# A change to a kernel

A Trainium2 kernel in raw Bass. Each change is traced through the code before it is run; then its result is given, and at the end why.

## The inputs

From the reference program:

~~~python
kernel_name = 'mk_conv_seq_d4_conv_nchw64_578b1a'
~~~

The reference program's inputs, by name, type and shape:

~~~text
x: float32 [4, 64, 64, 64]
L0_conv_dwh_w: float32 [64, 1, 3, 1]
L0_conv_dwh_b: float32 [64]
L0_conv_dww_w: float32 [64, 1, 1, 3]
L0_conv_dww_b: float32 [64]
L0_conv_conv_w: float32 [64, 64, 1, 1]
L0_conv_conv_b: float32 [64]
L0_conv_bn_g: float32 [64]
L0_conv_bn_b: float32 [64]
L0_conv_bn_m: float32 [64]
L0_conv_bn_v: float32 [64]
L0_conv_ln_g: float32 [64]
L0_conv_ln_b: float32 [64]
L0_conv_in_proj_w: float32 [256, 64]
L0_conv_convd_w: float32 [128, 1, 4]
L0_conv_convd_b: float32 [128]
L0_conv_x_proj_w: float32 [36, 128]
L0_conv_dt_proj_w: float32 [128, 4]
L0_conv_dt_proj_b: float32 [128]
L0_conv_A_log: float32 [128, 16]
L0_conv_Dp: float32 [128]
L0_conv_out_proj_w: float32 [64, 128]
L1_conv_hd_w: float32 [96, 64]
L1_conv_hm_in_w: float32 [384, 96]
L1_conv_hm_conv_w: float32 [192, 1, 4]
L1_conv_hm_conv_b: float32 [192]
L1_conv_hm_xproj_w: float32 [198, 192]
L1_conv_hm_dproj_w: float32 [192, 6]
L1_conv_hm_dproj_b: float32 [192]
L1_conv_hm_A_log: float32 [192, 96]
L1_conv_hm_D: float32 [192]
L1_conv_hm_out_w: float32 [96, 192]
L1_conv_hu_w: float32 [64, 96]
L1_conv_hn_gamma: float32 [64]
L1_conv_hn_beta: float32 [64]
L1_conv_hn_mean: float32 [64]
L1_conv_hn_var: float32 [64]
L1_conv_wd_w: float32 [96, 64]
L1_conv_wm_in_w: float32 [384, 96]
L1_conv_wm_conv_w: float32 [192, 1, 4]
L1_conv_wm_conv_b: float32 [192]
L1_conv_wm_xproj_w: float32 [198, 192]
L1_conv_wm_dproj_w: float32 [192, 6]
L1_conv_wm_dproj_b: float32 [192]
L1_conv_wm_A_log: float32 [192, 96]
L1_conv_wm_D: float32 [192]
L1_conv_wm_out_w: float32 [96, 192]
L1_conv_wu_w: float32 [64, 96]
L1_conv_wn_gamma: float32 [64]
L1_conv_wn_beta: float32 [64]
L1_conv_wn_mean: float32 [64]
L1_conv_wn_var: float32 [64]
L2_conv_w1: float32 [32, 64, 3, 3]
L2_conv_b1: float32 [32]
L2_conv_w2: float32 [9, 32, 1, 1]
L2_conv_b2: float32 [9]
L3_conv_in_proj_w: float32 [256, 64]
L3_conv_conv_w: float32 [128, 4]
L3_conv_conv_b: float32 [128]
L3_conv_x_proj_w: float32 [36, 128]
L3_conv_dt_proj_w: float32 [128, 4]
L3_conv_dt_proj_b: float32 [128]
L3_conv_A_log: float32 [128, 16]
L3_conv_D: float32 [128]
L3_conv_out_proj_w: float32 [64, 128]
L3_conv_proj_w: float32 [64, 64]
L3_conv_proj_b: float32 [64]
L3_conv_ln_g: float32 [64]
L3_conv_ln_b: float32 [64]
~~~

## The kernel

This version passes the check below. Parts that the changes do not touch are left out, as marked.

~~~python
from contextlib import ExitStack
import numpy as np
import concourse.bass as bass
from concourse import mybir
F32 = mybir.dt.float32
BF16 = mybir.dt.bfloat16
ALU = mybir.AluOpType
ACT = mybir.ActivationFunctionType
AX_X = mybir.AxisListType.X
B, C, H, W = 4, 64, 64, 64
L = H * W
NT = B * L
TOK = 512
ROWS = TOK // W
# ... lines 15 to 17 left out
HIST = 3
SLOT = HIST + TOK
PADR = 2 * H + 3
PADW = W + 2
# ... lines 22 to 24 left out
DX = 192
NX = 96
RX = 6
EX = 96
JB = DX // 64
SEQ = 64
NSEQ = TOK // SEQ
TB = 2 * SEQ
JQ = DX // 16
# ... lines 34 to 40 left out
        def sb(name, shape):
            return ctx.enter_context(nc.sbuf_tensor("a_" + name, shape, F32))
# ... lines 43 to 53 left out
        ident = sb("ident", [128, 128])
        scale = sb("scale", [128, 1])
# ... lines 56 to 70 left out
        s_img = [sem(f"a_image_loaded{n}") for n in range(4)]
# ... lines 72 to 79 left out
        CHUNKS = [(0, 0, 2 * ROWS + 1), (0, 2 * ROWS + 1, 5 * ROWS + 1), (0, 5 * ROWS + 1, H), (1, 0, H)]
# ... lines 81 to 228 left out
def phase_mamba(nc, sem, ident_in, tag, w, u_s, res_s, out_s, reset, final):
    with ExitStack() as ctx:
        def sb(name, shape, dtype=F32):
            return ctx.enter_context(nc.sbuf_tensor(tag + name, shape, dtype))
# ... lines 233 to 236 left out
        ident = sb("ident", [128, 128])
# ... lines 238 to 269 left out
        sp = sb("softplus", [D, TOK])
# ... lines 271 to 285 left out
        pf = ps("pf", [128, TOK])
# ... lines 287 to 289 left out
        py = ps("py", [128, 2, TOK])
# ... lines 291 to 306 left out
        s_res = [sem(tag + "residual0"), sem(tag + "residual1")]
        s_ready, s_done, s_out = sem(tag + "ready"), sem(tag + "tile_done"), sem(tag + "stored")
# ... lines 309 to 312 left out
        s_bb, s_cb, s_a, s_c = (sem(tag + n) for n in ("b_bcast", "c_bcast", "decay", "c_copied"))
        s_b, s_h, s_g, s_y = (sem(tag + n) for n in ("dbx", "states", "c_times_h", "y_added"))
        s_clear, s_sel = sem(tag + "sel_cleared"), sem(tag + "sel_made")
        s_st, s_yz, s_o = (sem(tag + n) for n in ("state_kept", "gated", "out_proj"))
# ... lines 317 to 325 left out
        with nc.Block() as block:
# ... lines 327 to 574 left out
            def _(pool):
                tt = nc.gpsimd.tensor_tensor
# ... lines 577 to 611 left out
            def _(pe):
# ... lines 613 to 644 left out
                def add(i, p, n):
# ... lines 646 to 696 left out
                for n in range(NS - LAG, NS):
                    add(TILES - 1, 1, n)
# ... lines 699 to 705 stand in the diff
        def ps(name, shape):
            return ctx.enter_context(nc.psum_tensor(tag + name, shape, F32))
        ident = sb("ident", [128, 128])
        tri = sb("tri", [128, TB])
        mask = sb("mask", [128, JB * TB])
# ... lines 711 to 742 left out
        pieces = sb("pieces", [128, 3, JB * TB], BF16)
        bct = sb("bct", [128, 2, 2 * 2 * NX])
        lt = sb("lt", [128, 2, 2 * JQ, TB], BF16)
        cbuf = sb("cbuf", [128, 2, 16, DX])
        rbuf = sb("rbuf", [128, 2, 16, DX])
# ... lines 748 to 757 stand in the diff
        pf = ps("pf", [128, 512])
        s_w, s_prep, s_wps, s_aexp, s_ac = (sem(tag + n) for n in ("weights", "prep_step", "weight_product", "a_exp", "a_step"))
        s_go, s_xt, s_pd = sem(tag + "prepared"), sem(tag + "input"), sem(tag + "pieces_stored")
        s_pad, s_clip, s_asel, s_dec = (sem(tag + n) for n in ("input_cleared", "a_clipped", "a_pieces", "decay_made"))
        s_lt = [sem(tag + "pieces_loaded0"), sem(tag + "pieces_loaded1")]
        s_ff, s_fe = sem(tag + "front_full"), sem(tag + "front_free")
        s_th, s_tz, s_act, s_ln, s_dt, s_sf, s_sfx = (sem(tag + n) for n in ("sig_x", "sig_z", "act_step", "log", "dt",
                                                                            "prefix", "suffix"))
        s_p1, s_rest, s_p2, s_pc = (sem(tag + n) for n in ("piece1", "piece_rest", "piece2", "piece3"))
        s_dx, s_dxt, s_e, s_c, s_r = (sem(tag + n) for n in ("dx", "dx_turned", "exponents", "c_made", "ratio_made"))
        s_x, s_z, s_wd, s_add, s_tr = (sem(tag + n) for n in ("products", "sums", "weighted", "added", "tree"))
# ... lines 769 to 775 stand in the diff
        TURNS = (NT2 - 2) // BODY
        TERM_S = (0, 0, 0, 1, 1, 1, 2, 2)
        TERM_A = (0, 1, 2, 0, 1, 2, 0, 1)
        Y_AT, O_AT, X_AT, DT_AT, BC_AT, Z_AT = 2, 3, 4, 5, 6, 7
        Y_SLOTS = {8: (0, 1), 9: (2, 3), 10: (4,), 11: (5,)}
# ... lines 781 to 791 stand in the diff
            return i >> bits if isinstance(i, int) else (i >> bits).with_bounds(min_val=0, max_val=1)
        def bodies(eng):
            yield 0, 0, 0, True, False
            with eng.Fori(0, TURNS) as m:
                for k in range(1, BODY + 1):
# ... lines 797 to 803 stand in the diff
        inT = raw[0:EX, 128:128 + 2 * DX]
        outw2 = raw[0:EX, 512:512 + 2 * DX].rearrange("e (j g d) -> e j g d", j=JB, g=2)
        upT = raw[0:EX, 1024:1024 + C]
        xpr2 = raw[0:RX, 1280:1280 + 2 * DX].rearrange("r (j g d) -> r j g d", j=JB, g=2)
        dtT = raw[0:RX, 1792:1792 + DX]
# ... lines 809 to 819 left out
        with nc.Block() as block:
            @block.sync
            def _(sp):
                def ld(dst, src):
                    sp.dma_start(dst, src).then_inc(s_w, 16)
                ld(ident[:], ident_in)
                for i in range(8):
                    ld(am[16 * i:16 * i + 16].rearrange("p (m n) -> p m n", n=NX),
                       w["alog"].rearrange("(m d) n -> d m n", d=16))
                for g in range(2):
                    q = slice(64 * g, 64 * g + 64)
                    ld(cols[q], w["cols"].rearrange("(j d) n -> d j n", j=JB))
# ... lines 832 to 838 stand in the diff
                        q = slice(64 * g, 64 * g + 64)
                        src = x_s[:, g * HT * TOK:(g + 1) * HT * TOK].rearrange("c (b h w) -> c b h w", b=2, w=W)
                        if vertical:
                            src = src[:, bass.ds(b2, 1), :, bass.ds(row, NSEQ)].squeeze(1)
                            dst = xt3[q, HIST:HIST + SEQ, half * NSEQ:(half + 1) * NSEQ]
                        else:
                            src = src[:, bass.ds(b2, 1), bass.ds(row, NSEQ), :].squeeze(1)
                            dst = xt3[q, half * NSEQ:(half + 1) * NSEQ, HIST:HIST + SEQ]
                        sp.dma_start(dst, src).then_inc(s_xt, 16)
# ... lines 848 to 870 stand in the diff
                v = nc.vector
                k = [0]
                def step(ins):
                    k[0] += 1
# ... lines 875 to 886 stand in the diff
                step(v.memset(consts[:], 1e-5))
# ... lines 888 to 916 left out
                for j in range(JB):
                    for g in range(2):
                        q = slice(64 * g, 64 * g + 64)
                        v.tensor_copy(wo[q, j, q], pz[q, 0, j * 64:j * 64 + 64])
                dve.wait_ge(s_aexp, 1)
# ... lines 922 to 928 stand in the diff
                    step(v.tensor_scalar(am, am, 5.0, None, ALU.min))
# ... lines 930 to 936 left out
                    v.scalar_tensor_tensor(asel, around, pick[:, 2:3], asel, ALU.mult, ALU.add).then_inc(s_asel, 1)
# ... lines 938 to 941 left out
                def make_xc(F, q):
                    dve.wait_ge(s_th, F + 1)
                    v.tensor_tensor(xc[:, q].rearrange("p j t -> p (j t)"), pf[:, 0:JB * TB], th[:],
                                    ALU.mult).then_inc(s_fe, 1)
                def prefix(F):
                    dve.wait_ge(s_dt, F + 1)
                    v.tensor_tensor_scan(sf[:], mask[:], dt[:], 0.0, ALU.mult, ALU.add).then_inc(s_sf, 1)
                def make_gate(F, q):
                    dve.wait_ge(s_tz, F + 1)
                    v.tensor_tensor(gate[:, q], pf[:, 0:JB * TB], th[:], ALU.mult).then_inc(s_fe, 1)
# ... lines 952 to 955 left out
                def product(T, par, P, bc_done):
# ... lines 957 to 960 left out
                    if P == 0:
                        dve.wait_ge(s_dxt, T + 1)
                        dve.wait_ge(s_fe, bc_done)
                    if P % 8 == 0:
                        dve.wait_ge(s_c, T * GRP + 3 * ch + 3)
# ... lines 966 to 971 left out
                    for m in range(2):
                        ins = v.scalar_tensor_tensor(
                            xr[:, P % 3, m * DX:(m + 1) * DX], cbuf[:, ch % 2, (n + m) % 16, :],
                            bct[:, par, g * 2 * NX + n + m:g * 2 * NX + n + m + 1], pdx[:, g * DX:(g + 1) * DX],
                            ALU.mult, ALU.mult)
                    ins.then_inc(s_x, 1)
                def dx_copy(F):
# ... lines 979 to 999 stand in the diff
                a_pieces()
# ... lines 1001 to 1035 left out
            def _(act):
# ... lines 1037 to 1066 left out
                def sig_z(f):
                    act.wait_ge(s_ff, f + 1)
                    a.activation(th[:], pf[:, 0:JB * TB], ACT.Sigmoid).then_inc(s_tz, 1)
                def parts(f):
                    act.wait_ge(s_ff, f + 1)
                    a.activation(ab[:], pf[:, 0:JB * TB], ACT.Abs).then_inc(s_act, 1)
                    a.activation(rl[:], pf[:, 0:JB * TB], ACT.Relu).then_inc(s_fe, 1)
# ... lines 1074 to 1078 left out
                def bc_copy(f, q):
                    act.wait_ge(s_ff, f + 1)
                    a.activation(bct[:, q], pf[:, 0:4 * NX], ACT.Copy).then_inc(s_fe, 1)
                def piece1(F):
                    act.wait_ge(s_sfx, F + 1)
                    if not (isinstance(F, int) and F == 0):
                        act.wait_ge(s_pd, F * 96)
                    a.activation(pieces[:, 0], sfx[:], ACT.Copy).then_inc(s_p1, 1)
                def piece2(F):
                    act.wait_ge(s_rest, F + 1)
                    a.activation(pieces[:, 1], rest[:], ACT.Copy).then_inc(s_p2, 1)
# ... lines 1090 to 1097 stand in the diff
                        a.activation(to[:], pf[:, 0:TB], ACT.Identity, bias=bsc[:, 1:2],
                                     scale=bsc[:, 0:1]).then_inc(s_fe, 1)
                def c_group(T, ch, j, free):
                    G = 3 * ch + j
                    if free:
                        act.wait_ge(s_z, T * PAIRS + 8 * ch - 8)
                    act.wait_ge(s_e, T * GRP + 2 * GRP + G + 1)
# ... lines 1105 to 1123 stand in the diff
                        act.wait_ge(s_fe, bc_done)
                    for P in mine[part:] if part == len(CUTS) - 1 else mine[part:part + 1]:
                        g, n, i = P // 48, (P % 48) * 2, SCALED.index(P)
                        if not start or i >= RING:
                            act.wait_ge(s_z, T * PAIRS + (SCALED[i - RING] + 1 if i >= RING else
                                                          SCALED[i - RING] + 1 - PAIRS))
                        for m in range(2):
                            ins = a.activation(tb[:, i % RING, m, :], tri[:], ACT.Copy,
                                               scale=bct[:, q, g * 2 * NX + n + m:g * 2 * NX + n + m + 1])
                        ins.then_inc(s_tb, 1)
                def r_group(T, ch, j, free):
                    G = 3 * ch + j
                    if free:
                        act.wait_ge(s_wd, T * PAIRS + 8 * ch - 6)
                    a.activation(rbuf[:, ch % 2, :, 64 * j:64 * j + 64].rearrange("p n (b d) -> p b n d", b=2),
                                 pe_e[:, G % 2 * 2:G % 2 * 2 + 2, :].rearrange("p b (n d) -> p b n d", d=32),
                                 ACT.Sigmoid, bias=R_BIAS, scale=-1.0).then_inc(s_r, 1)
# ... lines 1141 to 1150 left out
                for d in range(13, 16):
                    last = a.activation(decay[:, :, :, d], asel.rearrange("p (m n) -> p m n", n=NX), ACT.Identity,
                                        scale=low4[:, d:d + 1])
                last.then_inc(s_dec, 1)
                for j in range(2):
# ... lines 1156 to 1166 stand in the diff
                    for ch in range(12):
                        if ch == 11:
                            if last:
                                break
                            TT, nx, free, slot, ready = F, 0, True, q, base + BC_AT + 1
                        else:
                            TT, nx, free, slot, ready = T, ch + 1, not (first and ch == 0), par, None
                        fresh = first and ch == 0
# ... lines 1175 to 1182 left out
                        if not last:
# ... lines 1184 to 1186 left out
                                bc_copy(base + BC_AT, q)
                            if ch == 7:
# ... lines 1189 to 1195 stand in the diff
                            if ch == 3:
                                sig_x(base + X_AT)
# ... lines 1198 to 1205 left out
            def _(pool):
                tt = nc.gpsimd.tensor_tensor
                pool.wait_ge(s_go, 1)
                def steps(F):
                    pool.wait_ge(s_ln, F + 1)
                    tt(dt[:], rl[:], ab[:], ALU.subtract).then_inc(s_dt, 1)
# ... lines 1212 to 1222 left out
                def remainder(F):
                    pool.wait_ge(s_p1, F + 1)
                    tt(rest[:], sfx[:], pieces[:, 0], ALU.subtract).then_inc(s_rest, 1)
# ... lines 1226 to 1253 stand in the diff
                        pool.wait_ge(s_ff, T * 6 + Y_AT + 1)
                    tt(yb[:, :, g, :], sm[:, g, 0].rearrange("p (j d) -> p j d", j=JB),
                       sm[:, g, 1].rearrange("p (j d) -> p j d", j=JB), ALU.add).then_inc(s_add, 1)
# ... lines 1257 to 1261 left out
                for d in range(11, 13):
                    last = nc.gpsimd.tensor_scalar(decay[:, :, :, d], asel.rearrange("p (m n) -> p m n", n=NX),
                                                   low4[:, d:d + 1], None, ALU.mult)
                last.then_inc(s_dec, 1)
                for T, par, half, first, last in bodies(pool):
# ... lines 1267 to 1281 stand in the diff
                                make_dx(F, q)
                            if U == 26:
                                suffix(F)
                            if U == 29:
                                remainder(F)
# ... lines 1287 to 1293 stand in the diff
                pe.wait_ge(s_w, 16 * NW)
                t.matmul(pe_e[:, 0, 0:2 * DX], down2, inT, start=True, stop=True).then_inc(s_wps, 1)
                for kk in range(JB):
                    t.matmul(pe_e[:, 1 + kk, 0:DX], xpr2[:, kk].rearrange("r g d -> r (g d)"), dtT, start=True,
# ... lines 1298 to 1301 left out
                pe.wait_ge(s_go, 1)
                def front_bias(f, row):
                    if not (isinstance(f, int) and f == 0):
                        pe.wait_ge(s_fe, f)
# ... lines 1306 to 1335 left out
                def gate_proj(F, f, j):
                    if j == 0:
                        pe.wait_ge(s_fe, f)
# ... lines 1339 to 1346 left out
                def turn_dx(F, used):
                    pe.wait_ge(s_dx, F + 1)
                    if used is not None:
                        pe.wait_ge(s_x, used)
                    for j in range(JB):
                        mm = t.matmul(pdx[:, 0:2 * DX].rearrange("p (g e) -> p g e", g=2)[:, :, 64 * j:64 * j + 64],
                                      dx[:, j, :], ident[:].rearrange("p (g e) -> p g e", g=2), start=True, stop=True)
                    mm.then_inc(s_dxt, 1)
                def turn_y(T, q, f, k):
# ... lines 1356 to 1362 stand in the diff
                    else:
                        mm = t.matmul(dst, yb[:, j].rearrange("p g d -> p (g d)"), ident[:], start=False, stop=True)
                        if k == 2 * JB - 1:
                            mm.then_inc(s_ff, 1)
                def out_proj(f, j):
                    if j == 0:
                        pe.wait_ge(s_fe, f)
# ... lines 1370 to 1372 left out
                def fill(T, par, ch, j, b):
                    G = 3 * ch + j
                    if b == 0:
                        pe.wait_ge(s_r, T * GRP + G + 1)
                    g, n0 = ch // 6, ch % 6 * 16
                    for h in range(2):
                        m = j * 4 + 2 * b + h
                        dst = pe_e[:, G % 2 * 2 + b, :].rearrange("p (n d) -> p n d", d=32)[:, :, 16 * h:16 * h + 16]
                        mm = t.matmul(dst, lt[:, par, g * JQ + m, :], decay[:, m, n0:n0 + 16, :], start=True, stop=True)
                    if b == 1:
                        mm.then_inc(s_e, 1)
# ... lines 1384 to 1419 left out
                for T, par, half, first, last in bodies(pe):
                    F, q = T + 1, 1 - par
                    base = T * 6
                    for P in range(PAIRS):
                        ch, at = P // 8, P % 8
# ... lines 1425 to 1459 left out
                                gate_proj(F, base + Z_AT, P - 51)
                for k in range(2 * JB):
# ... lines 1462 to 1468 stand in the diff
        def ps(name, shape):
# ... lines 1470 to 1475 stand in the diff
        w2T = sb("w2T", [2 * MID, K9])
        w2 = sb("w2", [2 * MID, 2, K9])
# ... lines 1478 to 1486 left out
        sm = sb("sm", [128, BLK * 2])
# ... lines 1488 to 1498 left out
        s_w, s_prep, s_go = sem("f_weights"), sem("f_prep_step"), sem("f_prepared")
        s_h, s_h1, s_h2, s_l, s_lx = sem("f_conv1"), sem("f_biased"), sem("f_leaky"), sem("f_logits"), sem("f_shifted")
        s_d, s_ex, s_nw, s_t = sem("f_softmax_step"), sem("f_exp"), sem("f_weights_negated"), sem("f_transposed")
# ... lines 1502 to 1507 stand in the diff
            if isinstance(i, int):
                return i // TPB * (H + 1) + i % TPB * ROWS
            return (i >> 3).with_bounds(min_val=0, max_val=1) * (H + 1) + (i & 7) * ROWS
# ... lines 1511 to 1517 left out
            yield HT - 1, 1, (HT - 1) // 2, False, False
# ... lines 1519 to 1530 stand in the diff
                        i = m * 2 + p
                        sp.wait_ge(s_sum, i * (K9 - 1) + 2 * (K9 - 1))
                        for g in range(2):
                            q = slice(g * C, (g + 1) * C)
                            t = m * 2 + p + g * HT
                            sp.dma_start(x_s[:, bass.ds(t * TOK, TOK)], ot[q, p, :]).then_inc(s_out[p], 16)
# ... lines 1537 to 1540 left out
                sp.dma_start(slots_s[:, 0, 0:HIST], zero[:]).then_inc(s_edge, 16)
# ... lines 1542 to 1545 left out
            def _(dve):
                v = nc.vector
                k = [0]
                def step(ins):
# ... lines 1550 to 1555 stand in the diff
                v.memset(sel[:], 0.0)
# ... lines 1557 to 1573 left out
                def shifted(T):
                    dve.wait_ge(s_l, T + 1)
                    v.tensor_tensor(lg[:], pl[:, 0:BLK * 2 * K9].rearrange("p (m n) -> p m n", n=K9),
                                    b2r[:].unsqueeze(1).broadcast_to([128, BLK * 2, K9]), ALU.add).then_inc(s_d, 1)
# ... lines 1578 to 1591 left out
                def spread(T):
                    if not (isinstance(T, int) and T == 0):
                        dve.wait_ge(s_t, T)
                    v.tensor_scalar(lg[:, :, CENTER:CENTER + 1], lg[:, :, CENTER:CENTER + 1], 2.0, None,
                                    ALU.add).then_inc(s_nw, 1)
# ... lines 1597 to 1606 left out
                def product(T, n):
                    dve.wait_ge(s_wb, T * K9 + n + 1)
                    dve.wait_ge(s_sum, T * (K9 - 1) + max(n, 1))
                    v.tensor_tensor(pr[:, n, :].rearrange("p (r c) -> p r c", c=W),
                                    pw[:, n % 3, :].rearrange("p (r c) -> p r c", c=W),
                                    acc[:, bass.ds(row(T) + n // 3, ROWS), n % 3:n % 3 + W], ALU.mult).then_inc(s_pr, 1)
# ... lines 1613 to 1615 left out
                spread(0)
# ... lines 1617 to 1622 stand in the diff
                        if more and n == 1:
# ... lines 1624 to 1634 left out
            def _(act):
                a = nc.scalar
                act.wait_ge(s_w, 16 * NW)
                act.wait_ge(s_go, 1)
                def biased(T):
# ... lines 1640 to 1642 left out
                    a.activation(h1[:], ph[0:2 * MID, :], ACT.Identity, bias=b1[:]).then_inc(s_h1, 1)
# ... lines 1644 to 1668 left out
            def _(pool):
                tt = nc.gpsimd.tensor_tensor
# ... lines 1671 to 1680 left out
            def _(pe):
# ... lines 1682 to 1707 left out
                def spread(T, p, n):
                    if n == 0:
                        pe.wait_ge(s_wt, T + 1)
                    if n >= 3 or not (isinstance(T, int) and T == 0):
# ... lines 1712 to 1723 stand in the diff
                        spread(T, p, n)
# ... lines 1725 to 1731 left out
def build(nc, ins, out):
    seq_s = nc.dram_tensor("seq_s", [C, NT], F32).ap()
    hn_s = nc.dram_tensor("hn_s", [C, TILES + 1, SLOT], F32).ap()
    first_s = nc.dram_tensor("first_s", [C, NT], F32).ap()
# ... lines 1736 to 1741 stand in the diff
    def run(phase, *args, **kw):
        with nc.cleanup_on_exit():
# ... lines 1744 to 1753 stand in the diff
    def cc(*xs):
        return np.ascontiguousarray(np.concatenate([x.reshape(x.shape[0], -1) for x in xs], axis=1))
    t = np.ascontiguousarray
    out = {"x": t(a["x"].transpose(1, 0, 2, 3).reshape(C, NT)), "ident": np.eye(128, dtype=np.float32)}
# ... lines 1758 to 1795 left out
def kernel(**inputs):
# ... lines 1797 to 1799 left out
    arrays, ins = {}, {}
    for name, a in layouts(inputs).items():
        arrays[f"in_{name}"] = a
        ins[name] = nc.dram_tensor(f"in_{name}", a.shape, mybir.dt.from_np(a.dtype), kind="ExternalInput").ap()
# ... lines 1804 to 1808 left out
~~~

## The check

Each version is built for the chip and then run in the instruction-level simulator with its race detector on. The run must end, and the outputs must be finite and agree with the reference within bounds. A version can fail by a data race, a semaphore race, a deadlock, NaN or inf, wrong values, a read of memory that it has not written, or a refusal by the build. The simulator fills memory that was never written with NaN and refuses most reads of bytes that still belong to an earlier tile.

## Change 1, to the kernel above

~~~diff
--- before.py
+++ after.py
@@ -699,7 +699,7 @@
                 out_proj(TILES - 1, 1)
                 if final:
                     variance(TILES - 1, 1)
-def phase_axis(nc, sem, ident_in, tag, w, x_s, pd_s, acc, vertical):
+def phase_axis(nc, sem, ident_in, tag, w, x_s, pd_s, acc_s, vertical):
     with ExitStack() as ctx:
         def sb(name, shape, dtype=F32):
             return ctx.enter_context(nc.sbuf_tensor(tag + name, shape, dtype))
@@ -748,10 +748,16 @@
         xr = sb("xr", [128, 3, 2 * DX])
         wr = sb("wr", [128, 3, 4, DX])
         sm = sb("sm", [128, 2, 4, DX])
-        tb = sb("tb", [128, 4, 2, TB])
+        held = sb("held", [128, 2, 8, DX])
+        sent = sb("sent", [128, 2, 8, DX])
+        tb = sb("tb", [128, 6, 2, TB])
         yb = sb("yb", [128, JB, 2, 64])
         yz = th[:].rearrange("p (j t) -> p j t", j=JB)
-        to = sb("to", [128, TB])
+        if vertical:
+            stage = sb("stage", [128, H, 16])
+        else:
+            to = sb("to", [128, TB])
+            image = sb("image", [128, 2, TB])
         pe_e = ps("pe_e", [128, 4, 512])
         pz = ps("pz", [128, 2, 512])
         pdx = ps("pdx", [128, 512])
@@ -769,7 +775,9 @@
         s_r0, s_res = sem(tag + "residual_step"), sem(tag + "residual")
         s_xs = sem(tag + "columns_copied")
         s_tb = sem(tag + "scaled_triangle")
-        s_cb, s_xo, s_dxs = sem(tag + "c_times_b"), sem(tag + "other_products"), sem(tag + "dx_copied")
+        s_xo, s_dxs = sem(tag + "other_products"), sem(tag + "dx_copied")
+        s_da = sem(tag + "block_accumulated")
+        s_img, s_st = sem(tag + "image_loaded"), sem(tag + "image_stored")
         PAIRS, GRP, UN = 96, 36, 24
         NT2 = NT // (2 * TB)
         BODY = 6
@@ -781,11 +789,23 @@
         X_SLOTS = {20: (0,), 21: (1,), 22: (2,), 23: (3,), 24: (4, 5), 25: (6, 7), 26: (8,), 27: (9,), 28: (10,), 29: (11,)}
         DT_SLOTS = {33: (0, 1), 34: (2,), 35: (3,), 36: (4,), 37: (5,), 38: (6,), 39: (7,), 40: (8,)}
         BC_SLOTS = {44: (0,), 45: (1,), 46: (2,), 47: (3,), 48: (4, 5)}
-        OTHER = [P for P in range(PAIRS) if P % 8 == 7 or P % 16 == 11]
-        WIDE = [P for P in range(PAIRS) if P % 8 in (1, 5) or P % 16 == 3 or P in (26, 74)]
-        SCALED = WIDE
-        NS2, RING = len(SCALED), 4
+        OTHER = [P for P in range(4, PAIRS) if P % 8 in (3, 7) or P % 16 == 13]
+        WIDE = [P for P in range(PAIRS) if P % 2 == 1 and P not in OTHER]
+        SCALED = [P for P in range(PAIRS) if P % 2 == 1]
+        NS2, RING = len(SCALED), 6
         OWN = PAIRS - len(OTHER)
+        SENT = (0, 2, 4, 6, 8)
+        KEPT = [u for u in range(UN) if u // 2 not in SENT]
+        LATE = KEPT[-2]
+        ADD_NO, NA = {}, 0
+        for u in KEPT[1:]:
+            NA += 1
+            ADD_NO[u] = NA
+            if u == LATE:
+                NA += 2
+                HELD_NO = NA
+        NA += 1
+        ND = len(SENT) - 1
         def own(P):
             return sum(1 for k in range(P) if k not in OTHER)
         def upper(i, bits):
@@ -797,7 +817,7 @@
                     yield m * BODY + k, k % 2, m * (BODY // 2) + (k + 1) // 2, False, False
             for T in range(TURNS * BODY + 1, NT2):
                 yield T, T % 2, (T + 1) // 2, False, T == NT2 - 1
-        CUTS = (0, 1)
+        CUTS = (0, 1, 2)
         raw = cbuf[:].rearrange("p a n d -> p (a n d)")
         raw2 = rbuf[:].rearrange("p a n d -> p (a n d)")
         down2 = raw[0:EX, 0:128]
@@ -832,7 +852,9 @@
                     ld(bn[q], w["bn"])
                     ld(brow[:, :, q], w["rows"].rearrange("r (j d) -> j r d", j=JB))
                 def place(tile):
-                    return (0, 0) if isinstance(tile, int) else (sp.snap(upper(tile, 3)), sp.snap((tile & 7) * NSEQ))
+                    if isinstance(tile, int):
+                        return tile >> 3, (tile & 7) * NSEQ
+                    return sp.snap(upper(tile, 3)), sp.snap((tile & 7) * NSEQ)
                 def load_x(at, half):
                     b2, row = at
                     for g in range(2):
@@ -848,23 +870,60 @@
                 sp.wait_ge(s_pad, 1)
                 load_x(place(0), 0)
                 sp.wait_ge(s_go, 1)
-                with sp.Fori(0, NT2 // 8) as m:
+                def val(x):
+                    return x if isinstance(x, int) else sp.snap(x)
+                def store_columns(G, made):
+                    sp.wait_ge(s_fe, made)
+                    ring = G % 2 * 8 if isinstance(G, int) else sp.snap((G & 1) * 8)
+                    cols4 = acc_s.rearrange("p (b h w) -> p b h w", b=2, w=W)
+                    sp.dma_start(cols4[:, bass.ds(val(upper(G, 3)), 1), :, bass.ds(val((G & 7) * 8), 8)].squeeze(1),
+                                 stage[:, :, bass.ds(ring, 8)]).then_inc(s_st, 16)
+                def load_image(T, p):
+                    if not (isinstance(T, int) and T < 2):
+                        sp.wait_ge(s_st, val(T * 16 - 16))
+                    sp.dma_start(image[:, p, :], acc_s[:, bass.ds(val(T * TB), TB)]).then_inc(s_img, 16)
+                def store_image(T, p):
+                    sp.wait_ge(s_res, val(T + 2))
+                    sp.dma_start(acc_s[:, bass.ds(val(T * TB), TB)], image[:, p, :]).then_inc(s_st, 16)
+                def feed(m, k):
+                    F = m * 8 + k
+                    made, stored, used = val(F + 1), val(F * 96 + 96), val(F * GRP + GRP)
+                    sp.wait_ge(s_pc, made)
+                    for g in range(2):
+                        for i in range(3):
+                            sp.dma_start(pd_s[i, g * DX:(g + 1) * DX, :].rearrange("(j d) t -> d j t", j=JB),
+                                         pieces[64 * g:64 * g + 64, i].rearrange("p (j t) -> p j t", j=JB)
+                                         ).then_inc(s_pd, 16)
+                    if k in (2, 6):
+                        load_x(place(m * 2 + 1 if k == 2 else (m * 2 + 2) & 15), 1 if k == 2 else 0)
+                    sp.wait_ge(s_pd, stored)
+                    sp.wait_ge(s_e, used)
+                    for i in range(8):
+                        sp.dma_start(lt[16 * i:16 * i + 16, k % 2],
+                                     pd_s[TERM_S[i]].rearrange("(m d) t -> d m t", d=16)).then_inc(s_lt[k % 2], 16)
+                    if vertical:
+                        if k == 5:
+                            store_columns(m * 2, val(m * 48 + 24 + O_AT + 1))
+                        if k == 1 and not isinstance(m, int):
+                            store_columns(m * 2 - 1, val(m * 48 + O_AT + 1))
+                    else:
+                        if not (isinstance(F, int) and F < 2):
+                            store_image(F - 2, k % 2)
+                        if not (isinstance(F, int) and F < 1):
+                            load_image(F - 1, 1 - k % 2)
+                for k in range(8):
+                    feed(0, k)
+                with sp.Fori(0, NT2 // 8 - 1) as m:
                     for k in range(8):
-                        F = m * 8 + k
-                        made, stored, used = sp.snap(F + 1), sp.snap(F * 96 + 96), sp.snap(F * GRP + GRP)
-                        sp.wait_ge(s_pc, made)
-                        for g in range(2):
-                            for i in range(3):
-                                sp.dma_start(pd_s[i, g * DX:(g + 1) * DX, :].rearrange("(j d) t -> d j t", j=JB),
-                                             pieces[64 * g:64 * g + 64, i].rearrange("p (j t) -> p j t", j=JB)
-                                             ).then_inc(s_pd, 16)
-                        if k in (2, 6):
-                            load_x(place(m * 2 + 1 if k == 2 else (m * 2 + 2) & 15), 1 if k == 2 else 0)
-                        sp.wait_ge(s_pd, stored)
-                        sp.wait_ge(s_e, used)
-                        for i in range(8):
-                            sp.dma_start(lt[16 * i:16 * i + 16, k % 2],
-                                         pd_s[TERM_S[i]].rearrange("(m d) t -> d m t", d=16)).then_inc(s_lt[k % 2], 16)
+                        feed(m + 1, k)
+                if vertical:
+                    store_columns(NT2 // 4 - 1, (NT2 - 1) * 6 + X_AT + 2)
+                    sp.wait_ge(s_st, 16 * (NT2 // 4 + 2))
+                else:
+                    store_image(NT2 - 2, 0)
+                    load_image(NT2 - 1, 1)
+                    store_image(NT2 - 1, 1)
+                    sp.wait_ge(s_st, 16 * NT2)
                 sp.wait_ge(s_xt, 32 * (NT2 // 4 + 1))
             @block.vector
             def _(dve):
@@ -875,12 +934,6 @@
                     ins.then_inc(s_prep, 1)
                     dve.wait_ge(s_prep, k[0])
                 v.memset(xt[:], 0.0).then_inc(s_pad, 1)
-                if vertical:
-                    for r in (0, H + 1, 2 * H + 2):
-                        v.memset(acc[:, r, :], 0.0)
-                    for c in (0, W + 1):
-                        for r in (1, H + 2):
-                            v.memset(acc[:, r:r + H, c], 0.0)
                 for big in (inw, inz, wdt, wbc, wo):
                     v.memset(big[:], 0.0)
                 v.memset(mask[:], 1.0)
@@ -922,7 +975,8 @@
                 step(v.tensor_tensor(bsc[:, 0:1], bsc[:, 3:4], bn[:, 0:1], ALU.mult))
                 step(v.tensor_tensor(bsc[:, 2:3], bn[:, 2:3], bsc[:, 0:1], ALU.mult))
                 step(v.tensor_tensor(bsc[:, 1:2], bn[:, 1:2], bsc[:, 2:3], ALU.subtract))
-                for m, (s, n) in enumerate([(s_r, 2), (s_wd, 2), (s_add, UN), (s_res, 1), (s_e, 2 * GRP), (s_go, 1)]):
+                primed = [(s_r, 2), (s_wd, 2), (s_add, NA), (s_st, 32) if vertical else (s_res, 1), (s_e, 2 * GRP), (s_go, 1)]
+                for m, (s, n) in enumerate(primed):
                     v.memset(mark[:, m:m + 1], 0.0).then_inc(s, n)
                 def a_pieces():
                     dve.wait_ge(s_aexp, 2)
@@ -979,21 +1033,43 @@
                     if not (isinstance(F, int) and F == 0):
                         dve.wait_ge(s_xo, F * len(OTHER))
                     v.tensor_copy(dxs[:].rearrange("p g d -> p (g d)"), pdx[:, 0:2 * DX]).then_inc(s_dxs, 1)
+                def place(g, u, at):
+                    if u in KEPT:
+                        i = KEPT.index(u)
+                        return sm[:, g, at, :] if i == 0 else wr[:, i % 3, at, :]
+                    k, at = SENT.index(u // 2), u % 2 * 4 + at
+                    return held[:, g, at, :] if k == 0 else sent[:, k % 2, at, :]
+                def room(T, g, u):
+                    done = T * 2 * NA + g * NA
+                    if u in KEPT:
+                        i = KEPT.index(u)
+                        if i == 0:
+                            dve.wait_ge(s_add, done)
+                        elif i > 3:
+                            dve.wait_ge(s_add, done + NA + ADD_NO[KEPT[i - 3]])
+                        else:
+                            before = max(n for n in range(1, len(KEPT)) if n % 3 == i % 3)
+                            dve.wait_ge(s_add, done + ADD_NO[KEPT[before]])
+                        return
+                    k, first = SENT.index(u // 2), isinstance(T, int) and T == 0
+                    if u % 2 == 1:
+                        return
+                    if k == 0:
+                        if not first:
+                            dve.wait_ge(s_add, done - NA + HELD_NO)
+                    elif not (first and g == 0 and k < 3):
+                        dve.wait_ge(s_da, T * 32 * ND + (g * ND + k - 2) * 16)
                 def weighted(T, par, P):
                     g, n = P // 48, (P % 48) * 2
                     ch, u = P // 8, (P % 48) // 2
                     if P % 8 == 0:
                         dve.wait_ge(s_r, T * GRP + 3 * ch + 5)
-                    if P % 2 == 0:
-                        held = {0: 0, 1: UN - 2, 2: UN - 1, 3: UN - 1}.get(u, UN + u - 3)
-                        if not (isinstance(T, int) and T == 0 and g == 0 and u == 0):
-                            dve.wait_ge(s_add, T * 2 * UN + g * UN + held)
+                    if P % 2 == 0 and not (isinstance(T, int) and T == 0 and g == 0 and u == KEPT[0]):
+                        room(T, g, u)
                     dve.wait_ge(s_z, T * PAIRS + P + 1)
                     for m in range(2):
-                        at = (P % 2) * 2 + m
-                        dst = sm[:, g, at, :] if u == 0 else wr[:, u % 3, at, :]
                         ins = v.scalar_tensor_tensor(
-                            dst, pz[:, P % 2, m * DX:(m + 1) * DX],
+                            place(g, u, (P % 2) * 2 + m), pz[:, P % 2, m * DX:(m + 1) * DX],
                             bct[:, par, g * 2 * NX + NX + n + m:g * 2 * NX + NX + n + m + 1],
                             rbuf[:, ch % 2, (n + m) % 16, :], ALU.mult, ALU.mult)
                     ins.then_inc(s_wd, 1)
@@ -1090,8 +1166,9 @@
                 def out(T, f):
                     act.wait_ge(s_ff, f + 1)
                     if vertical:
-                        rows = acc[:, bass.ds(1 + upper(T, 5) * (H + 1), H), bass.ds(1 + (T & 31) * 2, 2)]
-                        a.activation(rows.rearrange("p h w -> p w h"), pf[:, 0:TB].rearrange("p (w h) -> p w h", h=H),
+                        act.wait_ge(s_st, (T >> 2) * 16 + 16)
+                        a.activation(stage[:, :, bass.ds((T & 7) * 2, 2)].rearrange("p h w -> p w h"),
+                                     pf[:, 0:TB].rearrange("p (w h) -> p w h", h=H),
                                      ACT.Identity, bias=bsc[:, 1:2], scale=bsc[:, 0:1]).then_inc(s_fe, 1)
                     else:
                         act.wait_ge(s_res, T + 1)
@@ -1105,19 +1182,6 @@
                     a.activation(cbuf[:, ch % 2, :, 64 * j:64 * j + 64].rearrange("p n (b d) -> p b n d", b=2),
                                  pe_e[:, G % 2 * 2:G % 2 * 2 + 2, :].rearrange("p b (n d) -> p b n d", d=32),
                                  ACT.Sigmoid, bias=C_BIAS).then_inc(s_c, 1)
-                def scale_c(T, q, ch, bc_done):
-                    for P in OTHER:
-                        if P // 8 != ch:
-                            continue
-                        g, n = P // 48, (P % 48) * 2
-                        act.wait_ge(s_c, T * GRP + 3 * ch + 3)
-                        if bc_done is not None:
-                            act.wait_ge(s_fe, bc_done)
-                        for m in range(2):
-                            c = cbuf[:, ch % 2, (n + m) % 16, :]
-                            ins = a.activation(c, c, ACT.Identity,
-                                               scale=bct[:, q, g * 2 * NX + n + m:g * 2 * NX + n + m + 1])
-                        ins.then_inc(s_cb, 1)
                 def triangles(T, q, ch, part, bc_done, start=False):
                     mine = [P for P in SCALED if P // 8 == ch]
                     if part == 0 and bc_done is not None:
@@ -1156,11 +1220,11 @@
                     c_group(0, 0, j, False)
                 for j in range(2):
                     r_group(0, 0, j, False)
-                for part in CUTS:
+                for part in CUTS[0:2]:
                     triangles(0, 0, 0, part, 3, True)
                 c_group(0, 0, 2, False)
                 r_group(0, 0, 2, False)
-                scale_c(0, 0, 0, 3)
+                triangles(0, 0, 0, 2, None, True)
                 for T, par, half, first, last in bodies(act):
                     F, q = T + 1, 1 - par
                     base = T * 6
@@ -1189,7 +1253,7 @@
                                 piece1(F)
                         c_group(TT, nx, 2, False)
                         r_group(TT, nx, 2, False)
-                        scale_c(TT, slot, nx, ready)
+                        triangles(TT, slot, nx, 2, None, fresh)
                         if not last:
                             if ch == 0 and vertical:
                                 columns(F, 4 if first else base + 2)
@@ -1226,28 +1290,40 @@
                 def piece3(F):
                     pool.wait_ge(s_p2, F + 1)
                     tt(pieces[:, 2], rest[:], pieces[:, 1], ALU.subtract).then_inc(s_pc, 1)
-                def residual(T, f):
+                def residual(T, p, f):
                     slot = (T & 7) * 2
                     pool.wait_ge(s_fe, f + 1)
                     to3 = to[:].rearrange("p (s l) -> p s l", l=SEQ)
                     tt(to3, to3, xt3[:, bass.ds(slot, 2), HIST:HIST + SEQ], ALU.add).then_inc(s_r0, 1)
                     pool.wait_ge(s_r0, T + 1)
-                    image = acc[:, bass.ds(1 + upper(T, 5) * (H + 1) + (T & 31) * 2, 2), 1:1 + W]
-                    tt(image, image, to3, ALU.add).then_inc(s_res, 1)
+                    pool.wait_ge(s_img, T * 16 + 16)
+                    tt(image[:, p, :], image[:, p, :], to[:], ALU.add).then_inc(s_res, 1)
                 def add(T, g, u):
+                    i, k = KEPT.index(u), SENT.index(u // 2 - 1) if u // 2 - 1 in SENT else 0
+                    if u % 2 == 0 and k > 1:
+                        pool.wait_ge(s_da, T * 32 * ND + (g * ND + k - 1) * 16)
                     pool.wait_ge(s_wd, T * PAIRS + g * 48 + 2 * u + 4)
-                    if u > 1:
-                        pool.wait_ge(s_add, T * 2 * UN + g * UN + UN + u - 1)
-                    tt(sm[:, g], sm[:, g], wr[:, u % 3], ALU.add).then_inc(s_add, 1)
+                    if i > 1:
+                        pool.wait_ge(s_add, T * 2 * NA + g * NA + NA + ADD_NO[u] - 1)
+                    tt(sm[:, g], sm[:, g], wr[:, i % 3], ALU.add).then_inc(s_add, 1)
+                def send(T, g, k):
+                    nc.gpsimd.dma_start(held[:, g].rearrange("p a d -> p (a d)"),
+                                        sent[:, k % 2].rearrange("p a d -> p (a d)"),
+                                        accum_op=ALU.add).then_inc(s_da, 16)
+                def add_held(T, g):
+                    pool.wait_ge(s_da, T * 32 * ND + (g + 1) * ND * 16)
+                    for n in range(2):
+                        pool.wait_ge(s_add, T * 2 * NA + g * NA + NA + HELD_NO - 2 + n)
+                        tt(sm[:, g], sm[:, g], held[:, g, 4 * n:4 * n + 4], ALU.add).then_inc(s_add, 1)
                 def product(T, P):
                     g, n, ch = P // 48, (P % 48) * 2, P // 8
                     if P == OTHER[0]:
                         pool.wait_ge(s_dxs, T + 1)
-                    pool.wait_ge(s_cb, T * len(OTHER) + OTHER.index(P) + 1)
+                    pool.wait_ge(s_c, T * GRP + 3 * ch + 3)
                     c2 = cbuf[:, ch % 2, n % 16:n % 16 + 2, :]
                     tt(c2, c2, dxs[:, g:g + 1, :].broadcast_to([128, 2, DX]), ALU.mult).then_inc(s_xo, 1)
                 def tree(T, g):
-                    pool.wait_ge(s_add, T * 2 * UN + g * UN + 2 * UN - 1)
+                    pool.wait_ge(s_add, T * 2 * NA + g * NA + 2 * NA - 1)
                     tt(sm[:, g, 0:2], sm[:, g, 0:2], sm[:, g, 2:4], ALU.add).then_inc(s_tr, 1)
                     pool.wait_ge(s_tr, T * 2 + g + 1)
                     if not (isinstance(T, int) and T == 0):
@@ -1267,15 +1343,19 @@
                     F, q = T + 1, 1 - par
                     for U in range(48):
                         g, u = U // UN, U % UN
-                        if u > 0:
+                        if u in KEPT[1:]:
                             add(T, g, u)
+                        if u % 2 == 0 and u // 2 - 1 in SENT[1:]:
+                            send(T, g, SENT.index(u // 2 - 1))
                         for P in OTHER:
                             if (P - 7) // 2 == U:
                                 product(T, P)
+                        if u == LATE:
+                            add_held(T, g)
                         if u == UN - 1:
                             tree(T, g)
                         if U == 10 and not first and not vertical:
-                            residual(T - 1, T * 6 + O_AT)
+                            residual(T - 1, 1 - par, T * 6 + O_AT)
                         if not last:
                             if U == 24:
                                 steps(F)
@@ -1287,7 +1367,7 @@
                             if U == 31:
                                 piece3(F)
                 if not vertical:
-                    residual(NT2 - 1, (NT2 - 1) * 6 + X_AT + 1)
+                    residual(NT2 - 1, 1, (NT2 - 1) * 6 + X_AT + 1)
             @block.tensor
             def _(pe):
                 t = nc.tensor
@@ -1356,7 +1436,7 @@
                     j = k // 2
                     if k == 0:
                         pe.wait_ge(s_fe, f)
-                        pe.wait_ge(s_add, T * 2 * UN + 3 * UN)
+                        pe.wait_ge(s_add, T * 2 * NA + 3 * NA)
                     dst = pf[:, j * TB:(j + 1) * TB]
                     if k % 2 == 0:
                         t.matmul(dst, diag_d[:, j, :], xc[:, q, j, :], start=True, stop=False)
@@ -1462,7 +1542,7 @@
                     turn_y(NT2 - 1, 1, (NT2 - 1) * 6 + X_AT, k)
                 for j in range(JB):
                     out_proj((NT2 - 1) * 6 + X_AT + 1, j)
-def phase_filter(nc, sem, ident_in, w, acc, x_s, slots_s):
+def phase_filter(nc, sem, ident_in, w, acc_s, x_s, slots_s):
     with ExitStack() as ctx:
         def sb(name, shape, dtype=F32):
             return ctx.enter_context(nc.sbuf_tensor("f_" + name, shape, dtype))
@@ -1470,6 +1550,7 @@
             return ctx.enter_context(nc.psum_tensor("f_" + name, shape, F32))
         MID, K9, BLK, REP = C // 2, 9, TOK // 128, 32
         CENTER = K9 // 2
+        acc = sb("acc", [128, PADR, PADW])
         ident = sb("ident", [128, 128])
         w1T = sb("w1T", [128, K9, MID])
         w1 = sb("w1", [128, K9, 2, MID])
@@ -1502,6 +1583,8 @@
         s_hi, s_rest, s_mid, s_wt = sem("f_high"), sem("f_rest"), sem("f_middle"), sem("f_weights_split")
         s_wb, s_pr, s_sum = sem("f_weight_bcast"), sem("f_product"), sem("f_summed")
         s_out, s_edge = [sem("f_stored0"), sem("f_stored1")], sem("f_edge_stored")
+        s_img = [sem(f"f_image_loaded{n}") for n in range(3)]
+        CHUNKS = [(0, 0, 2 * ROWS + 1), (0, 2 * ROWS + 1, H), (1, 0, H)]
         NW = 1 + 2 * 3 + 1
         OUTS = 6
         def row(i):
@@ -1519,12 +1602,20 @@
         with nc.Block() as block:
             @block.sync
             def _(sp):
+                image = acc_s.rearrange("p (b h w) -> p b h w", b=2, w=W)
+                def load_rows(n):
+                    b2, lo, hi = CHUNKS[n]
+                    r = 1 + b2 * (H + 1)
+                    sp.dma_start(acc[:, r + lo:r + hi, 1:1 + W], image[:, b2, lo:hi, :]).then_inc(s_img[n], 16)
+                load_rows(0)
                 sp.dma_start(ident[:], ident_in).then_inc(s_w, 16)
                 for g in range(2):
                     sp.dma_start(w1T[g * C:(g + 1) * C], w["w1T"]).then_inc(s_w, 16)
                     sp.dma_start(w2T[g * MID:(g + 1) * MID], w["w2T"]).then_inc(s_w, 16)
                     sp.dma_start(b1[g * MID:(g + 1) * MID], w["b1"]).then_inc(s_w, 16)
                 sp.dma_start(b2r[:], w["b2"].partition_broadcast(128)).then_inc(s_w, 16)
+                load_rows(1)
+                load_rows(2)
                 sp.wait_ge(s_go, 1)
                 with sp.Fori(0, HT // 2) as m:
                     for p in range(2):
@@ -1550,6 +1641,11 @@
                     k[0] += 1
                     ins.then_inc(s_prep, 1)
                     dve.wait_ge(s_prep, k[0])
+                for r in (0, H + 1, 2 * H + 2):
+                    v.memset(acc[:, r, :], 0.0)
+                for c in (0, W + 1):
+                    for r in (1, H + 2):
+                        v.memset(acc[:, r:r + H, c], 0.0)
                 v.memset(w1[:], 0.0)
                 v.memset(zero[:], 0.0)
                 v.memset(nw[:], 0.0)
@@ -1617,6 +1713,8 @@
                 leaky(1)
                 remainder(0, 0)
                 low(0, 0)
+                for n in range(3):
+                    dve.wait_ge(s_img[n], 16)
                 for T, p, half, more, behind in tiles(dve):
                     for n in range(K9):
                         product(T, n)
@@ -1712,12 +1810,15 @@
                         pe.wait_ge(s_pr, T * K9 + n - 2)
                     t.matmul(pw[:, n % 3, :], sel[:, n].rearrange("p g c -> p (g c)"), wt[:, p, :], start=True,
                              stop=True).then_inc(s_wb, 1)
+                pe.wait_ge(s_img[0], 16)
                 for n in range(K9):
                     conv(0, n)
                 logits(0)
                 for n in range(K9):
                     conv(1, n)
                 turned(0)
+                for n in (1, 2):
+                    pe.wait_ge(s_img[n], 16)
                 TAPS = ((0,), (1,), (2, 3), (4, 5), (6,), (7,), (8,), (), ())
                 for T, p, half, more, behind in tiles(pe):
                     for n in range(K9):
@@ -1736,6 +1837,7 @@
     filt_s = nc.dram_tensor("filt_s", [C, NT], F32).ap()
     slots_s = nc.dram_tensor("slots_s", [C, TILES + 1, SLOT], F32).ap()
     pieces_s = nc.dram_tensor("pieces_s", [3, 2 * DX, TB], BF16).ap()
+    acc_s = nc.dram_tensor("acc_s", [2 * C, 2 * L], F32).ap()
     ident = ins["ident"]
     def part(prefix):
         return {k[len(prefix):]: v for k, v in ins.items() if k.startswith(prefix)}
@@ -1744,10 +1846,9 @@
             phase(nc, lambda name: nc.alloc_semaphore(name=name), *args, **kw)
     run(phase_conv_norm, ident, ins, ins["x"], seq_s, hn_s)
     run(phase_mamba, ident, "m0_", part("M0_"), hn_s, seq_s, first_s, reset=True, final=False)
-    with nc.sbuf_tensor("acc", [128, PADR, PADW], F32) as acc:
-        run(phase_axis, ident, "h_", part("H_"), first_s, pieces_s, acc, vertical=True)
-        run(phase_axis, ident, "w_", part("W_"), first_s, pieces_s, acc, vertical=False)
-        run(phase_filter, ident, part("F_"), acc, filt_s, slots_s)
+    run(phase_axis, ident, "h_", part("H_"), first_s, pieces_s, acc_s, vertical=True)
+    run(phase_axis, ident, "w_", part("W_"), first_s, pieces_s, acc_s, vertical=False)
+    run(phase_filter, ident, part("F_"), acc_s, filt_s, slots_s)
     run(phase_mamba, ident, "m3_", part("M3_"), slots_s, filt_s, out, reset=False, final=True)
 def layouts(inputs):
     a = {k: np.asarray(v) for k, v in inputs.items()}
~~~

### Trace

1. Hunks in order.
- `acc` in SBUF becomes DRAM `acc_s`. The axis phase gains `held`, `sent`, `stage` or `image`, and a six-deep `tb`.
- `s_cb` goes; `s_da`, `s_img` and `s_st` come.
- OTHER, WIDE, SCALED, RING and CUTS change; SENT, KEPT, ADD_NO, NA and ND are new.
- Sync is restructured as `feed`, with column stores (vertical) or image loads and stores (horizontal).
- DVE drops the border memsets, primes NA and `s_st`, and gains `place` and `room`.
- ACT writes `stage`, loses `scale_c` and gains a third triangle part.
- Pool gains `send` and `add_held`; `residual` uses `image`.
- PE waits with NA. The filter loads `acc` in three chunks.

2. Space. `held` and `sent` are 12288 B each, `tb` grows 2048 B, and `stage` is 4096 B. The total is 30720 B, less the vertical phase's dropped `to`. The removed `acc` was 131*66*4 = 34584 B. The axis phase shrinks. In the filter phase `acc` only changes owner.

3. Constants. SENT covers u = 0,1,4,5,8,9,12,13,16,17. KEPT is 2,3,6,7,10,11,14,15,18,19,20,21,22,23. LATE is 22. ADD_NO runs 1 at u=3 to 12 at u=22, HELD_NO is 14, u=23 has 15, NA is 16 and ND is 4. Pool increments `s_add` 12 times through u=22, twice in `add_held`, once at u=23 and once in the tree, which makes 16. The counts agree.

4. Is `sm` or `wr` overwritten early? For i=0 the wait is `done` = 32T+16g. With 16 primed that is exactly the end of group (T-1,g). For i=1,2,3 `before` is 13,11,12, giving done+15, done+11 and done+12, the matching adds of the previous group. At T=0,g=0 these are at most 16 and the prime meets them. For i>3 the term `done + NA + ADD_NO[KEPT[i - 3]]` names the add three back. Closed.

5. Is the accumulate DMA ordered? Sends occur at u=6,10,14,18 for k=1..4, with `sent` slots 1,0,1,0. `add(6)` waits `s_wd` 96T+48g+16; after the prime of 2 this covers pairs 0 to 13 of the group, hence u=0,1,4,5. For k>1 `pool.wait_ge(s_da, T * 32 * ND + (g * ND + k - 1) * 16)` holds each send until the previous one has landed. `add_held` waits for all four. So one accumulate is in flight at a time, which meets the Trainium skill's DMA page on accumulates. DVE refills slot k after send k-2: T=0,g=0,k=3 waits 16 and k=4 waits 32. `held` is refilled after `done-NA+HELD_NO`, the second held add of (T-1,g). Closed.

6. Products. OTHER is 7,11,13,15,19,..., 29 odd pairs, so `(P - 7) // 2 == U` hits each once. B is no longer multiplied into C. SCALED now holds every odd pair, so the triangle carries B. The PE lines that pick the triangle are left out. Pool waits `s_c` 36T+3ch+3, the same count DVE uses. Triangle ring: i waits the sum of SCALED[i-6]; at ch=3 the last part waits `s_z` for pair 27. PE slot 33 then needs `sig_x`, later on ACT; pair 27 precedes it unless the unseen lag is above five. No cycle shows.

7. Vertical values. Store G=2m waits `s_fe` 48m+28; tile 8m+3 is output at f=(8m+4)*6+3=48m+27, so 28 is right. G=2m-1 waits 48m+4, also right. The last waits 63*6+6=384, the final projection. Column (G&7)*8 and batch G>>3 match tile T>>2. The end wait 16*18=288 is 32 primed plus 16 stores.

8. Filter. Chunk 0 fills padded rows 1 to 17; `conv(0)` and `conv(1)` read rows 0 to 17. Later readers wait for chunks 1 and 2, each on its own semaphore. Borders are memset by DVE before the `s_prep` steps. DVE products wait all three. This is sound.

9. Does `s_st` tell which store has landed? Horizontal, by hand:
- feed F=1: `load_image(0,0)`.
- feed F=2: `store_image(0,0)`, then `load_image(1,1)` with no `s_st` wait.
- feed F=3: `store_image(1,1)` waits `s_res` 3, which is residual 1. It does not wait for store 0. Then `load_image(2,0)` waits `s_st` 16.

At that wait stores 0 and 1 may both be in flight, and both add to `s_st`. The load overwrites `image[:, 0]`, which store 0 reads. Does anything else order store 0 before store 1? Residual 1 depends on load 1, which waited on no store; the `s_pd`, `s_e` and `s_pc` waits concern other DMAs. Nothing does.

10. The same at a middle trip, F=30: store 28 is issued, then load 29 waits 16*28=448. Stores 0 to 27 are meant, but store 27 was issued one feed earlier and no earlier wait reached it (load 28 waited 432). Increments of 27 and 28 can mix. The Trainium skill's DMA page says a DMA's 16 increments come from engines finishing independently and that two DMAs in flight on one semaphore make the intermediate value meaningless. Sharing the SP queue does not order them.

11. The vertical phase comes first. ACT waits `(T >> 2) * 16 + 16`. For group G=2 that is 48: 32 primed plus store 0. Store 1 needs only `s_fe` of tile 7's output (48*1+4=52). Before that ACT had waited at most 32, met by the prime. So when ACT reaches tile 8, stores 0 and 1 may both be outstanding and either can fill the count to 48, while tile 8 rewrites the ring half that store 0 reads. The neighbouring streams avoid this with pairs such as `s_lt[k % 2]` and `s_out[p]`; `s_st` has one semaphore for two slots. The prime of 32 from a DVE memset also conflicts with that page's rule that a DMA semaphore be 0 at first DMA use.

12. Remaining image ordering. `load_image` follows the earlier residual through `s_res`, so loads do not overlap on `s_img`. Pool's wait 16T+16 is sound. No deadlock: store F-2 needs residual at U=10, before `piece3` at U=31, which already released the feed.

13. Weighing. Arithmetic, held sums and space hold up. The fault that stands is `s_st`: a wait which increments of two different stores can meet, first at tile 8 of the vertical phase. The data overwrite behind it is the same fault, and the semaphore side should be reported first. The doubt is how strictly the detector treats stores many microseconds apart. The forecast is a semaphore race.

Verdict before the run: it fails with a semaphore race (chance of passing: 42 in 100).

### Result

The version passed the check. It also gave the right result on a Trainium2 chip.

## Why change 1 passed

A near version read memory that it had not written, or went out of bounds:

~~~text
RuntimeError: Attempt to read data for sbuf tensor h_dxs (id: 102) accessed memory that's potentially conflicting with
  - m0_cv (line 232, 
~~~

From that version to this one (the hunks that bear on the fault; 6 others are left out):

~~~diff
--- before.py
+++ after.py
@@ -790,5 +790,5 @@
         DT_SLOTS = {33: (0, 1), 34: (2,), 35: (3,), 36: (4,), 37: (5,), 38: (6,), 39: (7,), 40: (8,)}
         BC_SLOTS = {44: (0,), 45: (1,), 46: (2,), 47: (3,), 48: (4, 5)}
-        OTHER = [P for P in range(PAIRS) if P % 8 in (3, 7) or P % 16 == 13]
+        OTHER = [P for P in range(4, PAIRS) if P % 8 in (3, 7) or P % 16 == 13]
         WIDE = [P for P in range(PAIRS) if P % 2 == 1 and P not in OTHER]
         SCALED = [P for P in range(PAIRS) if P % 2 == 1]
~~~

The easiest place to break was the Pool share of the products. The dispatch is `if (P - 7) // 2 == U:` with U from 0 to 47, and the only wait for the copied operand is `if P == OTHER[0]: pool.wait_ge(s_dxs, T + 1)`. The passing line is `OTHER = [P for P in range(4, PAIRS) ...]`. It gives 23 + 6 = 29 pairs starting at 7, so P=7 meets U=0 and takes the `s_dxs` wait before the first read of `dxs`. P=11, 13 and 15 follow at U=2, 3 and 4.

The near version's `range(PAIRS)` put P=3 first. (3 - 7) // 2 is -2, which no U equals. That product was never issued, and the `s_dxs` wait tied to it vanished. P=7 then read `dxs` with no wait for `dx_copy`. The message names the read of `h_dxs` while its bytes conflict with `m0_cv` from an earlier phase. It does not name the reader; the Pool product is the likely one.

`len(OTHER)` would also have been 30 against 29 increments of `s_xo` per tile, so a wait for all 30 would starve later (not run).

The deciding rule comes from the code: a wait keyed to a list's first element exists only if that element is dispatched.

The trace in hindsight. Steps 9 to 11 went wrong, and step 13 with them: the `s_st` fault it calls standing, and its forecast of a semaphore race, rest on those steps. Step 9 says of the two stores "Nothing does" order them. The DMA page says a semaphore increment lands only after every earlier write from that SDMA engine, across its queues.

In the horizontal phase, store T-1 is followed on the same queue by `load_image(T)`. Both move 128 partitions, so both use 16 engines. Residual T waits `s_img` at 16T+16, and store T waits for that residual, so store T-1 has landed before store T is issued. In the vertical phase, full `s_pd` waits, whose DMAs have 64 partitions and hence 16 engines, stand between successive column stores. Step 10's mixed counts and step 11's early 48 therefore do not occur. The trace dismissed these waits as concerning "other DMAs".

Step 11's point about priming with 32 does depart from the page's zero-at-first-use rule. The chip result was nevertheless right.

Step 6 correctly found 29 pairs each dispatched once, but never checked `P == OTHER[0]`, the only `s_dxs` wait.

To carry over. When a list of work items changes, check that its first item is really dispatched if a wait hangs on it. Before calling two DMAs on one semaphore a race, follow full-count waits on later DMAs of the same queue that use the same engines.
